# Causal attention followed by a top-2 routed gated MLP with normalisation

A Trainium2 kernel in raw Bass, and a series of changes to it. Each change is traced through the code, then its result is given.

The kernel runs four batches of 16 row tiles, with one instruction stream per engine and semaphores as the only order between engines. The tensor engine projects `g` into PSUM banks 0 to 3, and `score` later uses the same banks for score chunks of at most 512 keys. The vector engine takes row maxima, the scalar engine exponentiates, and the probabilities are turned and multiplied with `v` into bank `ATTN`. Most products are sums of three float32r products of high and low parts in `split_product`. A second stage reads `x1_scratch` back through the two slots of `x1_in`, turns the tiles on the tensor engine, and accumulates gated activations in bank `ACC`, from which rows `0:E` of the output are formed.

## The inputs

The reference program's inputs, by name, type and shape:

~~~text
L0_attn_x: float32 [4, 2048, 512]
L0_attn_qkv: float32 [512, 1536]
L0_attn_o_proj: float32 [512, 512]
L0_attn_gamma: float32 [512]
L0_attn_beta: float32 [512]
L0_ffn_w1: float32 [512, 512]
L0_ffn_w3: float32 [512, 512]
L0_ffn_w2: float32 [512, 512]
L0_ffn_wr: float32 [8, 512]
~~~

## The kernel

This version passes the check below. Parts that the changes do not touch are left out, as marked.

~~~python
from contextlib import ExitStack
import concourse.bass as bass
from concourse import mybir
from concourse.alu_op_type import AluOpType as ALU
F32 = mybir.dt.float32
F32R = mybir.dt.float32r
BF16 = mybir.dt.bfloat16
U32 = mybir.dt.uint32
ACT = mybir.ActivationFunctionType
AX = mybir.AxisListType
P = 128
D = 512
DC = D // P
EPS = 1e-5
MASKED = -3.0e38
E = 8
TOP_K = 2
DMA = 16
def attention_mlp(nc, x, wq_t, wk_t, wv_t, wo, gamma, beta, w1_t, w3_t, w2_t, wr_t, out):
    B, S = 4, x.shape[0] // 4
    TILES = S // P
    GROUP = 4
    GROUPS = TILES // GROUP
    SCALE = float(D) ** -0.5
    def chunks(t):
        return t // GROUP + 1
    def key_start(t, c):
        return GROUP * P * c - (P if c == chunks(t) - 1 and t % GROUP == 0 and t else 0)
    def width(t, c):
        return (key_start(t, c + 1) if c + 1 < chunks(t) else (t + 1) * P) - key_start(t, c)
    SLOTS = 4
    USES = TILES // SLOTS
    BEFORE = [sum(chunks(u) for u in range(t)) for t in range(TILES + 1)]
    CHUNKS = BEFORE[TILES]
    x1_scratch = nc.dram_tensor("x1_scratch", [B * S, D], F32, kind="Internal").ap()
    with ExitStack() as whole:
        def sb(name, shape, dt=F32, ctx=whole):
            return ctx.enter_context(nc.sbuf_tensor(name, shape, dt))
        def sem(name):
            return whole.enter_context(nc.semaphore(name))
        psum = whole.enter_context(nc.psum_tensor("psum", [P, 8, 512], F32))
        ident = sb("ident", [P, P])
        ident_bf = sb("ident_bf", [P, P], BF16)
        mask_bf = sb("mask_bf", [P, P], BF16)
        unused = sb("unused", [P, 1])
        minus_half = sb("minus_half", [P, 2])
# ... lines 47 to 88 left out
        ATTN = 6
        XBANK = 7
# ... lines 91 to 94 left out
        PARTS = (slice(0, 1), slice(1, DC))
# ... lines 96 to 127 left out
        x_variance = sem("x_variance")
        x_rstd = sem("x_rstd")
        x_shift = sem("x_shift")
        variance_ready = sem("variance_ready")
        rstd_ready = sem("rstd_ready")
        shift_ready = sem("shift_ready")
        own = sem("own")
        PAIRS = TILES // 2
        FIRST_PAIRS = 3
        PEELED = 2
        XUNITS = 4
        def turn_bank(n):
            return TURN0 + n % 2
        TURNS = []
        for t in range(TILES):
            if t < GROUP:
                TURNS.append(("v", t))
            if t % GROUP == GROUP - 1 and t + 1 < TILES:
                TURNS += [("v", t + 1 + j) for j in range(GROUP)]
            TURNS += [("p", t, c) for c in range(chunks(t))]
        def turn_use(t, c):
            return TURNS.index(("p", t, c))
        def v_use(tile):
            return TURNS.index(("v", tile))
        NG = B * S // (GROUP * P)
        stage2 = ExitStack()
        whole.enter_context(stage2)
        x1_in = sb("x1_in", [P, 2, GROUP, D], F32, stage2)
        x1t_hi = sb("x1t_hi", [P, DC, GROUP * P], F32R, stage2)
        x1t_lo = sb("x1t_lo", [P, DC, GROUP * P], F32R, stage2)
        h1_hi = sb("h1_hi", [P, DC, GROUP * P], F32R, stage2)
        h1_lo = sb("h1_lo", [P, DC, GROUP * P], F32R, stage2)
        wr_s = sb("wr_s", [P, DC, P], F32R, stage2)
        gates_s = sb("gates_s", [P, GROUP, P], F32R, stage2)
        h2_hi = sb("h2_hi", [P, 2, D], F32R, stage2)
        h2_lo = sb("h2_lo", [P, 2, D], F32R, stage2)
        wr_raw = sb("wr_raw", [P, DC, E], F32, stage2)
        taken = 2 * GROUP * D + 4 * DC * GROUP * P + DC * P + GROUP * P + 4 * D + DC * E
        sb("not_yet_free", [P, 2 * DC * S - taken + (1 + SLOTS) * D + 64], F32, stage2)
        act_f = sb("act_f", [P, 2, D], F32, stage2)
        logits_t = sb("logits_t", [P, GROUP * P], F32, stage2)
        fold_rows = sb("fold_rows", [P, P], F32, stage2)
        expert_f = sb("expert_f", [P, GROUP, E], F32, stage2)
        euler = sb("euler", [P, GROUP, E], F32, stage2)
        logits = sb("logits", [P, GROUP, E], F32, stage2)
        lmax = sb("lmax", [P, GROUP], F32, stage2)
        shifted = sb("shifted", [P, GROUP, E], F32, stage2)
        expo = sb("expo", [P, GROUP, E], F32, stage2)
        esum = sb("esum", [P, GROUP], F32, stage2)
        erec = sb("erec", [P, GROUP], F32, stage2)
        route = sb("route", [P, GROUP, E], F32, stage2)
        best = sb("best", [P, GROUP, 8], F32, stage2)
        best_at = sb("best_at", [P, GROUP, 8], U32, stage2)
        best_at_f = sb("best_at_f", [P, GROUP, 8], F32, stage2)
        chosen = sb("chosen", [P, TOP_K, GROUP, E], F32, stage2)
        picked = sb("picked", [P, GROUP, E], F32, stage2)
        kept = sb("kept", [P, GROUP, E], F32, stage2)
        ksum = sb("ksum", [P, GROUP], F32, stage2)
        krec = sb("krec", [P, GROUP], F32, stage2)
        gate_f = sb("gate_f", [P, GROUP, E], F32, stage2)
        w2_sb = sb("w2_sb", [P, DC, D], F32, stage2)
        acc_sb = sb("acc_sb", [P, D], F32, stage2)
        acc_t = sb("acc_t", [P, DC, P], F32, stage2)
        rows = sb("rows", [E, D], F32, stage2)
        rows_out = sb("rows_out", [E, D], F32, stage2)
        rstats = sb("rstats", [E, 6], F32, stage2)
        rmeanvar = sb("rmeanvar", [E, 2], F32, stage2)
        rvar_eps = sb("rvar_eps", [E, 1], F32, stage2)
        rrstd = sb("rrstd", [E, 1], F32, stage2)
        LOGIT = 4
        LOGIT_T = 5
        ACC = 7
        FINAL = 6
# ... lines 201 to 211 left out
        wr_split = sem("wr_split")
        x1_loaded = [sem(f"x1_loaded{i}") for i in range(2)]
        x1_turned = sem("x1_turned")
        x1t_hi_ready = sem("x1t_hi_ready")
# ... lines 216 to 222 left out
        logits_product = sem("logits_product")
        logits_copied = sem("logits_copied")
        logits_turned = sem("logits_turned")
        logits_shifted = sem("logits_shifted")
        exp_ready = sem("exp_ready")
        gates_ready = sem("gates_ready")
        gated = sem("gated")
        rown = sem("rown")
        acc_done = sem("acc_done")
        acc_copied = sem("acc_copied")
        acc_turned = sem("acc_turned")
        acc_t_ready = sem("acc_t_ready")
        rows_product = sem("rows_product")
        rows_loaded = sem("rows_loaded")
        rows_variance = sem("rows_variance")
        rows_rstd = sem("rows_rstd")
        rows_ready = sem("rows_ready")
        rows_stored = sem("rows_stored")
        def fold_bank(n):
            return n if n < 7 else 3
        def h2_bank(n):
            return (n + 2) % 4
        def split_product(pe, bank, ws, w_lo, ms, m_lo_, first, last, n=512):
            o = psum[:, bank, 0:n]
            pe.matmul(o, ws, ms, start=first, stop=False, skip_group_check=True)
            pe.matmul(o, w_lo, ms, start=False, stop=False, skip_group_check=True)
            return pe.matmul(o, ws, m_lo_, start=False, stop=last, skip_group_check=True)
        block = whole.enter_context(nc.Block())
        start_at_one = [*out_stored, out_ready, shift_ready, xt_ready, affine_ready, probs_turned, pv_done, probs_ready, pt_ready,
                        attn_read, h2_ready, h1_hi_ready, h2_hi_ready, logits_copied]
        @block.sync
        def _(sp):
            for s in start_at_one:
                sp.sem_inc(s, 1)
            weights = [w.rearrange("(c p) n -> p c n", p=P) for w in (wq_t, wk_t, wv_t, wo)]
            for pair in range(2):
                for part, c in enumerate(PARTS):
                    for i in (2 * pair, 2 * pair + 1):
                        sp.dma_start(raw[i][:, c, :], weights[i][:, c, :]).then_inc(weights_loaded[i][part], DMA)
                if pair == 0:
                    sp.dma_start(gamma_sb[:], gamma).then_inc(affine_loaded, DMA)
                    sp.dma_start(beta_sb[:], beta).then_inc(affine_loaded, DMA)
            def store_x1(b, t):
                sp.wait_ge(x1_ready, b * TILES + t + 1)
                sp.dma_start(x1_scratch[bass.ds(b * S + t * P, P), :], tok[:, t % SLOTS, :]).then_inc(x1_stored[t % SLOTS], DMA)
            def store_out(b, t):
                sp.wait_ge(out_ready, 1 + b * TILES + t + 1)
                sp.dma_start(out[bass.ds(b * S + t * P, P), :], tok[:, t % SLOTS, :]).then_inc(out_stored[t % SLOTS], DMA)
            def tile(b, t, before=True):
                slot = t % SLOTS
                sp.wait_ge(out_stored[slot], 1 + (b * USES + t // SLOTS) * DMA)
                sp.dma_start(tok[:, slot, :], x[bass.ds(b * S + t * P, P), :]).then_inc(res_loaded[slot], DMA)
                if t >= 2:
                    store_x1(b, t - 2)
                elif before:
                    store_x1(b - 1, TILES + t - 2)
                if t >= 3:
                    store_out(b, t - 3)
                elif before:
                    store_out(b - 1, TILES + t - 3)
            for t in range(3):
                tile(0, t, before=False)
            with sp.Fori(0, B - 1) as b:
                for t in range(3, TILES):
                    tile(b, t)
                for t in range(3):
                    tile(b + 1, t)
            for t in range(3, TILES):
                tile(B - 1, t)
            for t in range(TILES - 2, TILES):
                store_x1(B - 1, t)
            for t in range(TILES - 3, TILES - 1):
                store_out(B - 1, t)
            for i in range(SLOTS):
                sp.wait_ge(x1_stored[i], B * USES * DMA)
            sp.wait_ge(pv_done, 1 + B * CHUNKS)
            sp.dma_start(w2_sb[:], w2_t.rearrange("(c p) n -> p c n", p=P)).then_inc(w2_loaded, DMA)
            sp.dma_start(rows[:], x1_scratch[0:E, :]).then_inc(rows_loaded, DMA)
            with sp.Fori(1, NG // 2) as h:
                for s in range(2):
                    sp.wait_ge(x1_turned, (2 * h - 1 + s) * DC)
                    sp.dma_start(x1_in[:, s], x1_scratch[bass.ds((2 * h + s) * 512, 512), :].rearrange("(t p) d -> p t d", p=P)).then_inc(x1_loaded[s], DMA)
            store_out(B - 1, TILES - 1)
            sp.wait_ge(rows_ready, 1)
            for i in range(SLOTS):
                sp.wait_ge(out_stored[i], 1 + B * USES * DMA)
            sp.dma_start(out[0:E, :], rows_out[:]).then_inc(rows_stored, DMA)
            sp.wait_ge(rows_stored, DMA)
        @block.gpsimd
        def _(pool):
            pool.memset(ident[:], 0.0).then_inc(consts_memset, 1)
            pool.memset(ident_bf[:], 0.0).then_inc(consts_memset, 1)
            pool.memset(mask_bf[:], 0.0).then_inc(consts_memset, 1)
            pool.wait_ge(consts_memset, 3)
            for m in (ident, ident_bf):
                pool.affine_select(out=m[:], in_=m[:], compare_op=ALU.not_equal, fill=1.0, base=0,
                                   pattern=[[-1, P]], channel_multiplier=1).then_inc(consts_ready, 1)
            pool.affine_select(out=mask_bf[:], in_=mask_bf[:], compare_op=ALU.is_ge, fill=MASKED, base=0,
                               pattern=[[-1, P]], channel_multiplier=1).then_inc(consts_ready, 1)
            pool.memset(minus_half[:], -0.5).then_inc(small_consts_ready, 1)
            pool.memset(minus_one[:], -1.0).then_inc(small_consts_ready, 1)
            pool.memset(eps[:], EPS).then_inc(small_consts_ready, 1)
            pool.wait_ge(small_consts_ready, 3)
            def scale_and_shift(a, z, rooted, roots_before, done):
                o = slice(0, z - a)
                pool.tensor_tensor(var_eps[:, a:z], meanvar[:, a:z, 1], eps[:, o], ALU.add).then_inc(rooted, 1)
                pool.tensor_tensor(minus_mean[:, a:z], meanvar[:, a:z, 0], minus_one[:, o], ALU.mult).then_inc(rooted, 1)
                pool.wait_ge(rooted, roots_before + 2)
                pool.tensor_tensor(rstd[:, a:z], var_eps[:, a:z], minus_half[:, o], ALU.pow).then_inc(rooted, 1)
                pool.wait_ge(rooted, roots_before + 3)
                pool.tensor_tensor(shift[:, a:z], minus_mean[:, a:z], rstd[:, a:z], ALU.mult).then_inc(done, 1)
            def norm_x(b, pair):
                n = b * PAIRS + pair
                pool.wait_ge(x_variance, n + 1)
                scale_and_shift(2, 4, x_rstd, n * 3, x_shift)
            def norm_behind(b, t, a=0, z=2):
                n = b * TILES + t
                pool.wait_ge(variance_ready, n + 1)
                if z == 2:
                    pool.wait_ge(out_ready, 1 + n - 1)
                scale_and_shift(a, z, rstd_ready, n * 3, shift_ready)
            def tile(b, t, last=False, before=True):
                g, k = t // GROUP, t % GROUP
                pool.wait_ge(res_loaded[t % SLOTS], (b * USES + t // SLOTS + 1) * DMA)
# ... lines 347 to 362 left out
            def batch(b, last):
                for t in range(PEELED, TILES):
                    tile(b, t, last)
                if not last:
                    for t in range(PEELED):
                        tile(b + 1, t)
            for pair in range(FIRST_PAIRS):
                norm_x(0, pair)
            for t in range(PEELED):
                tile(0, t, before=False)
            with pool.Fori(0, B - 1) as b:
                batch(b, False)
            batch(B - 1, True)
            pool.wait_ge(scores_ready, B * CHUNKS)
            for buffer in (wr_s, gates_s, h2_hi, h2_lo):
# ... lines 378 to 386 left out
            pool.iota(expert_f[:], pattern=[[0, GROUP], [1, E]], base=0, channel_multiplier=0,
                      allow_small_or_imprecise_dtypes=True).then_inc(iota_ready, 1)
            pool.memset(euler[:], 2.718281828459045).then_inc(euler_ready, 1)
            pool.wait_ge(euler_ready, 1)
            norm_behind(B - 1, TILES - 1)
            def exp(i):
                pool.wait_ge(logits_shifted, i + 1)
                pool.tensor_tensor(expo[:], euler[:], shifted[:], ALU.pow).then_inc(exp_ready, 1)
# ... lines 395 to 401 left out
        def _(act):
            def weights_to_hi(pair, chunks_=range(DC)):
                for c in chunks_:
                    for i in (2 * pair, 2 * pair + 1):
                        act.wait_ge(weights_loaded[i][min(c, 1)], DMA)
                        act.activation(raw_hi[i][:, c, :], raw[i][:, c, :], ACT.Copy).then_inc(weights_hi, 1)
            def fold_to_hi(pair):
                for n in range(pair * DC, (pair + 1) * DC):
                    act.wait_ge(fold_done, n + 1)
                    act.activation((m_hi, wvo_hi)[pair][:, n % DC, :], psum[:, fold_bank(n), :], ACT.Copy).then_inc(fold_hi, 1)
            def load_x(b, pair):
                for slot in range(2):
                    act.dma_start(xin[:, slot, :], x[bass.ds(b * S + (2 * pair + slot) * P, P), :]).then_inc(x_loaded[slot], DMA)
            def turn_x(b, g, u, more=True):
                n = g * XUNITS + u
                act.wait_ge(xt_ready, 1 + b * (GROUPS * XUNITS) + n)
# ... lines 418 to 428 left out
            def project_g(b, g):
                for j in range(DC):
                    act.wait_ge(g_projected, b * (GROUPS * DC) + g * DC + j + 1)
                    act.activation(g_hi[:, j, :], psum[:, j, :], ACT.Copy).then_inc(g_hi_ready, 1)
            def normalise(slot, o, y):
                return act.activation(o, y, ACT.Identity, bias=shift[:, slot:slot + 1], scale=rstd[:, slot:slot + 1])
            def norm_x(b, pair):
                act.wait_ge(x_shift, b * PAIRS + pair + 1)
                normalise(2, xin[:, 0, :], xin[:, 0, :])
                normalise(3, xin[:, 1, :], xin[:, 1, :]).then_inc(x_normed, 1)
            def norm_behind(b, t, slots=(0, 1)):
# ... lines 440 to 443 left out
                if 1 in slots:
                    slot = (t - 1) % SLOTS
                    act.wait_ge(x1_stored[slot], (b * USES + (t - 1) // SLOTS + 1) * DMA)
                    y = tok[:, slot, :]
                    normalise(1, y, y).then_inc(out_ready, 1)
            def project_v(b, tile):
                act.wait_ge(v_projected, b * TILES + tile + 1)
                act.activation(v_hi[:, tile, :], psum[:, turn_bank(v_use(tile)), :], ACT.Copy).then_inc(v_hi_ready, 1)
            def exp(b, t, c):
                if c == 0:
                    act.wait_ge(bias_ready, b * TILES + t + 1)
                w, at = width(t, c), key_start(t, c)
                if t:
                    overlap = [u for u in range(chunks(t - 1)) if key_start(t - 1, u) < at + w]
                    act.wait_ge(probs_turned, 1 + b * CHUNKS + BEFORE[t - 1] + overlap[-1] + 1)
                act.activation(probs[:, at:at + w], psum[:, c, 0:w], ACT.Exp, bias=bias[:, t % 2:t % 2 + 1],
                               scale=SCALE, accum_out=sums4[:, t % 2, c:c + 1]).then_inc(probs_ready, 1)
            def exp_first(b):
                act.wait_ge(bias_ready, (b + 1) * TILES + 1)
                act.wait_ge(probs_turned, 1 + b * CHUNKS + BEFORE[TILES - 1] + 1)
                w = width(0, 0)
                act.activation(probs[:, 0:w], psum[:, 0, 0:w], ACT.Exp, bias=bias[:, 0:1],
                               scale=SCALE, accum_out=sums4[:, 0, 0:1]).then_inc(probs_ready, 1)
            def turn_probs(b, t, c):
                n = BEFORE[t] + c
                act.wait_ge(probs_turned, 1 + b * CHUNKS + n + 1)
                act.wait_ge(pv_done, 1 + b * CHUNKS + max(n - 1, 0))
                w = width(t, c)
                act.activation(pt_hi[:, n % 2, 0:w], psum[:, turn_bank(turn_use(t, c)), 0:w], ACT.Copy).then_inc(pt_hi_ready, 1)
            def load_w13(j):
                for n in (j, j + 1):
                    w = (w1_t, w3_t)[n // DC]
                    act.dma_start(xin[:, n % 2, :], w[n % DC * P:(n % DC + 1) * P, :]).then_inc(w13_loaded[n % 2], DMA)
            def split_w13(j):
                for n in (j, j + 1):
                    act.wait_ge(w13_loaded[n % 2], (n // 2 + 1) * DMA)
                    act.activation((w1_hi, w3_hi)[n // DC][:, n % DC, :], xin[:, n % 2, :], ACT.Copy).then_inc(w13_hi, 1)
            def tile(b, t, last=False, before=True):
                g, k = t // GROUP, t % GROUP
                more = g + 1 < GROUPS
                n_next = chunks(t + 1) if t + 1 < TILES else 0
                turn_probs(b, t, 0)
                if more and k == 0:
                    turn_x(b, g + 1, 0)
                if chunks(t) > 1:
                    turn_probs(b, t, 1)
                if more and k == 0:
# ... lines 491 to 497 left out
                if more and k == 1:
                    norm_x(b, 2 * (g + 1) + 1)
                for c in range(max(chunks(t), n_next)):
                    if c >= 2 and c < chunks(t):
                        turn_probs(b, t, c)
                    if more and k == 2 and c == chunks(t) - 1:
                        turn_x(b, g + 1, 3, more=not (last and g + 2 == GROUPS))
                    if c < n_next:
# ... lines 506 to 542 left out
                if last and t == TILES - 2:
# ... lines 544 to 546 left out
                    for i in range(2):
                        act.dma_start(x1_in[:, i], x1_scratch[i * 512:(i + 1) * 512, :].rearrange("(t p) d -> p t d", p=P)).then_inc(x1_loaded[i], DMA)
                    act.dma_start(wr_raw[:], wr_t.rearrange("(c p) n -> p c n", p=P)).then_inc(wr_loaded, DMA)
            def batch(b, last):
                for t in range(PEELED, TILES):
                    tile(b, t, last)
                if not last:
                    for t in range(PEELED):
                        tile(b + 1, t)
# ... lines 556 to 575 left out
            for t in range(PEELED):
                tile(0, t, before=False)
            with act.Fori(0, B - 1) as b:
                batch(b, False)
            batch(B - 1, True)
            def turn_x1(i, c):
                act.wait_ge(x1_turned, i * DC + c + 1)
                act.activation(x1t_hi[:, c, :], psum[:, c, :], ACT.Copy).then_inc(x1t_hi_ready, 1)
            def silu(bank, n, hi, done):
                act.activation(act_f[:, n % 2, :], psum[:, bank, :], ACT.Silu)
                act.activation(hi, psum[:, bank, :], ACT.Silu).then_inc(done, 1)
# ... lines 587 to 621 left out
        def _(dve):
            def carry_wait():
                dve.memset(unused[:], 0.0)
            def weights_to_lo(pair, chunks_=range(DC)):
                for c in chunks_:
                    for k in range(2):
                        i = 2 * pair + k
                        dve.wait_ge(weights_hi, pair * 2 * DC + 2 * c + k + 1)
                        dve.tensor_tensor(raw_lo[i][:, c, :], raw[i][:, c, :], raw_hi[i][:, c, :], ALU.subtract).then_inc(weights_split, 1)
            def fold_to_lo(pair):
                hi, lo = ((m_hi, m_lo), (wvo_hi, wvo_lo))[pair]
                for n in range(pair * DC, (pair + 1) * DC):
                    dve.wait_ge(fold_hi, n + 1)
                    dve.tensor_tensor(lo[:, n % DC, :], psum[:, fold_bank(n), :], hi[:, n % DC, :], ALU.subtract).then_inc(fold_split, 1)
            FIRST_OWN = FIRST_PAIRS + 1 + 8
            OWN = PAIRS + TILES + TILES * 3 + (TILES - GROUP)
            count, last_own = [0], [0]
            at_batch = [0]
            def mine(instruction):
                instruction.then_inc(own, 1)
                count[0] += 1
                dve.wait_ge(own, at_batch[0] * OWN + count[0])
            def statistics(rows_of, a, z, requested):
                for s in range(a, z):
                    done = dve.bn_stats(stats[:, s, :], rows_of(s))
                mine(done)
                carry_wait()
                for s in range(a, z):
                    done = dve.bn_aggr(meanvar[:, s, :], stats[:, s, :])
                done.then_inc(requested, 1)
            def norm_x(b, pair):
                for s in range(2):
                    dve.wait_ge(x_loaded[s], b * (TILES // 2 * DMA) + (pair + 1) * DMA)
                statistics(lambda s: xin[:, s - 2, :], 2, 4, x_variance)
# ... lines 656 to 665 left out
            def split_g(b, g):
                for j in range(DC):
                    dve.wait_ge(g_hi_ready, b * (GROUPS * DC) + g * DC + j + 1)
                    dve.tensor_tensor(g_lo[:, j, :], psum[:, j, :], g_hi[:, j, :], ALU.subtract).then_inc(g_ready, 1)
            def split_v(b, tile):
                dve.wait_ge(v_hi_ready, b * TILES + tile + 1)
                dve.tensor_tensor(v_lo[:, tile, :], psum[:, turn_bank(v_use(tile)), :], v_hi[:, tile, :],
                                  ALU.subtract).then_inc(v_ready, 1)
            def split_probs(b, t, c):
                n, w = BEFORE[t] + c, width(t, c)
                dve.wait_ge(pt_hi_ready, b * CHUNKS + n + 1)
                dve.tensor_tensor(pt_lo[:, n % 2, 0:w], psum[:, turn_bank(turn_use(t, c)), 0:w],
                                  pt_hi[:, n % 2, 0:w], ALU.subtract).then_inc(pt_ready, 1)
            def chunk_max(b, t, c):
                dve.wait_ge(scores_ready, b * CHUNKS + BEFORE[t] + c + 1)
                return dve.tensor_reduce((rowmax if chunks(t) == 1 else rowmax4)[:, c:c + 1], psum[:, c, 0:width(t, c)], AX.X, ALU.max)
            def row_bias(b, t):
                mine(chunk_max(b, t, chunks(t) - 1))
                if chunks(t) > 1:
                    mine(dve.tensor_reduce(rowmax[:], rowmax4[:, 0:chunks(t)], AX.X, ALU.max))
                dve.tensor_scalar(bias[:, t % 2:t % 2 + 1], rowmax[:], -SCALE, None, ALU.mult).then_inc(bias_ready, 1)
            def row_sum(b, t):
                dve.wait_ge(probs_ready, 1 + b * CHUNKS + BEFORE[t + 1])
                mine(dve.tensor_reduce(rowsum[:], sums4[:, t % 2, 0:chunks(t)], AX.X, ALU.add))
                mine(dve.reciprocal(rinv[:, t % 2:t % 2 + 1], rowsum[:]))
            def residual(b, t):
                dve.wait_ge(pv_done, 1 + b * CHUNKS + BEFORE[t + 1])
                dve.wait_ge(res_doubled, b * TILES + t + 1)
                y = tok[:, t % SLOTS, :]
                dve.scalar_tensor_tensor(out=y, in0=psum[:, ATTN, :], scalar=rinv[:, t % 2:t % 2 + 1], in1=y,
                                         op0=ALU.mult, op1=ALU.add).then_inc(attn_read, 1)
            def norm_behind(b, t, a=0, z=2):
                if z == 2:
                    dve.wait_ge(shift_ready, 1 + b * TILES + t)
                    dve.wait_ge(x1_ready, b * TILES + t)
                if a == 0:
                    dve.wait_ge(attn_read, 1 + b * TILES + t + 1)
                statistics(lambda s: tok[:, (t - s) % SLOTS, :], a, z, variance_ready)
            def split_w13(j):
                for n in (j, j + 1):
                    dve.wait_ge(w13_hi, n + 1)
                    dve.tensor_tensor((w1_lo, w3_lo)[n // DC][:, n % DC, :], xin[:, n % 2, :], (w1_hi, w3_hi)[n // DC][:, n % DC, :],
                                      ALU.subtract).then_inc(w13_split, 1)
            def tile(b, t, last=False, before=True):
                g, k = t // GROUP, t % GROUP
                more = g + 1 < GROUPS
                if t:
                    residual(b, t - 1)
                if t + 1 < TILES:
                    for c in range(chunks(t + 1) - 1):
                        chunk_max(b, t + 1, c)
                split_probs(b, t, 0)
# ... lines 718 to 721 left out
                row_sum(b, t)
                if chunks(t) > 1:
                    split_probs(b, t, 1)
                if more and k == 0:
# ... lines 726 to 744 left out
                if t == TILES - 1 and not last:
                    split_x(b + 1, 0, 3)
                if chunks(t) > 2:
                    split_probs(b, t, 2)
                if t == TILES - 1 and not last:
                    split_g(b + 1, 0)
                if chunks(t) > 3:
                    split_probs(b, t, 3)
                if t == TILES - 1 and last:
# ... lines 754 to 785 left out
            def split_wr():
                dve.wait_ge(zeros_ready, 4)
                dve.wait_ge(wr_loaded, DMA)
                dve.tensor_copy(wr_s[:, :, 0:E], wr_raw[:]).then_inc(wr_hi, 1)
                dve.wait_ge(wr_hi, 1)
                dve.tensor_tensor(wr_s[:, :, E:2 * E], wr_raw[:], wr_s[:, :, 0:E], ALU.subtract).then_inc(wr_split, 1)
            def split_first_x1():
                for c in range(DC):
                    dve.wait_ge(x1t_hi_ready, c + 1)
                    dve.tensor_tensor(x1t_lo[:, c, :], psum[:, c, :], x1t_hi[:, c, :], ALU.subtract).then_inc(x1t_ready, 1)
# ... lines 796 to 812 left out
            for t in range(PEELED):
                tile(0, t, before=False)
            assert count[0] == FIRST_OWN
            with dve.Fori(0, B - 1) as b:
                batch(b, False)
            batch(B - 1, True)
            dve.wait_ge(iota_ready, 1)
            ROUTE = 15
            def group(i, last):
                count = [0]
                def mine(instruction):
                    instruction.then_inc(rown, 1)
                    count[0] += 1
                    dve.wait_ge(rown, i * ROUTE + count[0])
                def spread(a):
                    return a.unsqueeze(2).to_broadcast([P, GROUP, E])
                def split_x1(c):
                    dve.wait_ge(x1t_hi_ready, (i + 1) * DC + c + 1)
                    dve.tensor_tensor(x1t_lo[:, c, :], psum[:, c, :], x1t_hi[:, c, :], ALU.subtract).then_inc(x1t_ready, 1)
                def split_h2(n):
                    dve.wait_ge(h2_hi_ready, 1 + i * 4 + n + 1)
                    dve.tensor_tensor(h2_lo[:, n % 2, :], act_f[:, n % 2, :], h2_hi[:, n % 2, :], ALU.subtract).then_inc(h2_ready, 1)
                def split_h1(n):
                    dve.wait_ge(h1_hi_ready, 1 + i * 4 + n + 1)
                    dve.tensor_tensor(h1_lo[:, n, :], act_f[:, n % 2, :], h1_hi[:, n, :], ALU.subtract).then_inc(h1_ready, 1)
                dve.wait_ge(logits_product, i + 1)
                dve.tensor_copy(logits_t[:], psum[:, LOGIT, :]).then_inc(logits_copied, 1)
# ... lines 840 to 883 left out
            with dve.Fori(0, NG - 1) as i:
                group(i, False)
            at_batch[0], count[0] = B - 1, last_own[0]
            norm_behind(B, 0, 1, 2)
            group(NG - 1, True)
            dve.wait_ge(rows_loaded, DMA)
            dve.wait_ge(rows_product, 1)
# ... lines 891 to 901 left out
        def _(pe):
# ... lines 903 to 914 left out
            def turn_x(b, g, u):
# ... lines 916 to 924 left out
                last.then_inc(x_turned, 1)
            def project_g(b, g, first=False):
                pe.wait_ge(probs_ready, 1 + b * CHUNKS + BEFORE[GROUP * g])
                at = slice(GROUP * g * P, GROUP * (g + 1) * P)
# ... lines 929 to 933 left out
                        cols = slice(j * P, (j + 1) * P)
                        for c in (2 * half, 2 * half + 1):
                            last = split_product(pe, j, m_hi[:, c, cols], m_lo[:, c, cols],
                                                 xt_hi[:, c, at], xt_lo[:, c, at], c == 0, c == DC - 1)
                        if half == 1:
                            last.then_inc(g_projected, 1)
            def project_v(b, tile):
                n = v_use(tile)
                free_turn_bank(b, n)
                at = slice(tile * P, (tile + 1) * P)
                for c in range(DC):
                    last = split_product(pe, turn_bank(n), xt_hi[:, c, at], xt_lo[:, c, at],
                                         wvo_hi[:, c, :], wvo_lo[:, c, :], c == 0, c == DC - 1)
                last.then_inc(v_projected, 1)
            def free_turn_bank(b, n):
                if n < 2:
                    pe.wait_ge(pt_ready, 1 + b * CHUNKS)
                elif TURNS[n - 2][0] == "v":
                    pe.wait_ge(v_ready, b * TILES + TURNS[n - 2][1] + 1)
                else:
                    _, t, c = TURNS[n - 2]
                    pe.wait_ge(pt_ready, 1 + b * CHUNKS + BEFORE[t] + c + 1)
            def score(b, t, c):
                pe.wait_ge(probs_ready, 1 + b * CHUNKS + (min(BEFORE[t - 1] + c + 1, BEFORE[t]) if t else 0))
                w = width(t, c)
                q = slice(t % GROUP * P, (t % GROUP + 1) * P)
                keys = slice(key_start(t, c), key_start(t, c) + w)
                for k in range(DC):
                    if c == 0 and t % GROUP == 0:
                        pe.wait_ge(g_ready, b * (GROUPS * DC) + (t // GROUP) * DC + k + 1)
                    last = split_product(pe, c, g_hi[:, k, q], g_lo[:, k, q], xt_hi[:, k, keys], xt_lo[:, k, keys],
                                         k == 0, k == DC - 1, w)
                    if k == 0 and c == chunks(t) - 1:
                        pe.matmul(psum[:, c, w - P:w], ident_bf[:], mask_bf[:], start=False, stop=False, skip_group_check=True)
                last.then_inc(scores_ready, 1)
            def turn_probs(b, t, c):
                n = turn_use(t, c)
                pe.wait_ge(probs_ready, 1 + b * CHUNKS + BEFORE[t] + c + 1)
                free_turn_bank(b, n)
                for k in range(width(t, c) // P):
                    last = pe.transpose(psum[:, turn_bank(n), k * P:(k + 1) * P],
                                        probs[:, key_start(t, c) + k * P:key_start(t, c) + (k + 1) * P], ident[:])
                last.then_inc(probs_turned, 1)
            def attend(b, t, c):
                n = BEFORE[t] + c
                if c == 0:
                    pe.wait_ge(attn_read, 1 + b * TILES + t)
                    if t < GROUP or t % GROUP == 0:
                        pe.wait_ge(v_ready, b * TILES + (t + 1 if t < GROUP else t + GROUP))
                pe.wait_ge(pt_ready, 1 + b * CHUNKS + n + 1)
                blocks = width(t, c) // P
                for k in range(blocks):
                    at = slice(k * P, (k + 1) * P)
                    key = key_start(t, c) // P + k
                    last = split_product(pe, ATTN, pt_hi[:, n % 2, at], pt_lo[:, n % 2, at], v_hi[:, key, :], v_lo[:, key, :],
                                         key == 0, c == chunks(t) - 1 and k == blocks - 1)
                last.then_inc(pv_done, 1)
            def tile(b, t, last=False, before=True):
                g, k = t // GROUP, t % GROUP
                more = g + 1 < GROUPS
                if t + 1 < TILES:
                    for c in range(chunks(t + 1) - 1):
                        score(b, t + 1, c)
                turn_probs(b, t, 0)
                if more and k == 0:
                    turn_x(b, g + 1, 0)
                if t + 1 < TILES:
                    score(b, t + 1, chunks(t + 1) - 1)
                if more and k == 0:
                    turn_x(b, g + 1, 1)
# ... lines 1004 to 1009 left out
                if t + 1 < GROUP:
                    project_v(b, t + 1)
                for c in range(chunks(t)):
                    if c + 1 < chunks(t):
                        turn_probs(b, t, c + 1)
                    if more and k == 2 and c == chunks(t) - 1:
                        turn_x(b, g + 1, 3)
                    if c == 1 and t == TILES - 2 and not last:
# ... lines 1018 to 1030 left out
            def batch(b, last):
                for t in range(PEELED, TILES):
                    tile(b, t, last)
                if not last:
                    project_v(b + 1, 0)
                    for t in range(PEELED):
                        tile(b + 1, t)
# ... lines 1038 to 1045 left out
            fold_weights(1, range(1, DC))
            project_g(0, 0, first=True)
            score(0, 0, 0)
            project_v(0, 0)
            for t in range(PEELED):
                tile(0, t, before=False)
            with pe.Fori(0, B - 1) as b:
                batch(b, False)
            batch(B - 1, True)
            def turn_x1(slot, c):
                for t in range(GROUP):
                    last = pe.transpose(psum[:, c, t * P:(t + 1) * P], x1_in[:, slot, t, c * P:(c + 1) * P], ident[:])
                last.then_inc(x1_turned, 1)
            def gate(i, n, before=False):
                if n == 0:
                    pe.wait_ge(gates_ready, 2 * i + 2)
                pe.wait_ge(h2_ready, 1 + i * 4 + (0 if before else n + 1))
                pe.matmul(psum[:, ACC, :], gates_s[:, n, :], h2_hi[:, n % 2, :], start=False, stop=False, skip_group_check=True)
                pe.matmul(psum[:, ACC, :], gates_s[:, n, :], h2_lo[:, n % 2, :], start=False, stop=False, skip_group_check=True).then_inc(gated, 1)
            def group(i, last_group, parity):
                pe.wait_ge(logits_copied, 1 + i)
                for c in range(DC):
                    pe.wait_ge(x1t_ready, i * DC + c + 1)
                    pe.matmul(psum[:, LOGIT, :], wr_s[:, c, :], x1t_hi[:, c, :], start=(c == 0), stop=False)
                    last = pe.matmul(psum[:, LOGIT, :], wr_s[:, c, :], x1t_lo[:, c, :], start=False, stop=(c == DC - 1))
                last.then_inc(logits_product, 1)
                for n in range(DC):
# ... lines 1073 to 1078 left out
                    if n == 0:
                        gate(i, 3, before=True)
                        pe.wait_ge(logits_copied, 1 + i + 1)
                        for t in range(GROUP):
                            last = pe.transpose(psum[:, LOGIT_T, t * P:(t + 1) * P], logits_t[:, t * P:(t + 1) * P], ident[:])
                        last.then_inc(logits_turned, 1)
                if not last_group:
                    pe.wait_ge(x1_loaded[1 - parity], loads(parity))
                    for c in range(2):
                        pe.wait_ge(h1_hi_ready, 1 + i * 4 + c + 1)
                        turn_x1(1 - parity, c)
                for n in range(GROUP):
# ... lines 1091 to 1095 left out
                    for c in range(DC):
                        if n == 0:
                            pe.wait_ge(h1_ready, i * 4 + c + 1)
                        if n >= 2 and c == 1:
                            gate(i, n - 2)
                        last = split_product(pe, h2_bank(n), h1_hi[:, c, at], h1_lo[:, c, at], w3_hi[:, c, :], w3_lo[:, c, :], c == 0, c == DC - 1)
                    last.then_inc(h2_product, 1)
                    if n == 2 and not last_group:
# ... lines 1104 to 1106 left out
                gate(i, 2)
            pe.wait_ge(x1_loaded[0], DMA)
            pe.wait_ge(probs_ready, 1 + B * CHUNKS)
            for c in range(DC):
                turn_x1(0, c)
            pe.wait_ge(zeros_ready, 4)
            pe.matmul(psum[:, ACC, :], gates_s[:, 0, :], h2_hi[:, 0, :], start=True, stop=False, skip_group_check=True)
            pe.wait_ge(fold_ready, 1)
            pe.wait_ge(wr_split, 1)
            pe.wait_ge(w13_split, 2 * DC)
            with pe.Fori(0, NG // 2 - 1) as h:
                for parity in range(2):
                    def loads(parity_):
                        return h * DMA + (1 + parity_) * DMA
                    group(2 * h + parity, False, parity)
            def loads(parity_):
                return (NG // 2) * DMA
            group(NG - 2, False, 0)
            group(NG - 1, True, 1)
            gate(NG - 1, 3)
            pe.drain().then_inc(acc_done, 1)
            pe.wait_ge(acc_copied, 1)
            pe.wait_ge(h2_hi_ready, 1 + NG * 4)
            for c in range(DC):
                pe.matmul(psum[:, c, 0:P], acc_sb[:, c * P:(c + 1) * P], fold_rows[:], start=True, stop=True).then_inc(acc_turned, 1)
            pe.wait_ge(w2_loaded, DMA)
            for c in range(DC):
# ... lines 1134 to 1136 left out
def kernel(L0_attn_x, L0_attn_qkv, L0_attn_o_proj, L0_attn_gamma, L0_attn_beta, L0_ffn_w1, L0_ffn_w3, L0_ffn_w2, L0_ffn_wr):
# ... lines 1138 to 1155 left out
    arrays = {f"in_{k}": np.ascontiguousarray(a) for k, a in arrays.items()}
    nc = bacc.Bacc("TRN2", target_bir_lowering=False, num_devices=1)
    args = [nc.dram_tensor(k, a.shape, mybir.dt.from_np(a.dtype), kind="ExternalInput").ap() for k, a in arrays.items()]
    out = nc.dram_tensor("out_dram", arrays["in_x"].shape, F32, kind="ExternalOutput").ap()
# ... lines 1160 to 1163 left out
~~~

## The check

Each version is built for the chip and then run in the instruction-level simulator with its race detector on. The run must end, and the outputs must be finite and agree with the reference within bounds. A version can fail by a data race (a PSUM bank conflict among them), a semaphore race, a deadlock, NaN or inf, wrong values, a read of memory that it has not written, or a refusal by the build. The simulator fills memory that was never written with NaN and refuses most reads of bytes that still belong to an earlier tile.

## Change 1, to the kernel above

~~~diff
--- before.py
+++ after.py
@@ -958,13 +958,14 @@
                 w = width(t, c)
                 q = slice(t % GROUP * P, (t % GROUP + 1) * P)
                 keys = slice(key_start(t, c), key_start(t, c) + w)
+                diagonal = c == chunks(t) - 1
                 for k in range(DC):
                     if c == 0 and t % GROUP == 0:
                         pe.wait_ge(g_ready, b * (GROUPS * DC) + (t // GROUP) * DC + k + 1)
+                    if diagonal and k == 0:
+                        pe.matmul(psum[:, c, w - P:w], ident_bf[:], mask_bf[:], start=True, stop=False, skip_group_check=True)
                     last = split_product(pe, c, g_hi[:, k, q], g_lo[:, k, q], xt_hi[:, k, keys], xt_lo[:, k, keys],
-                                         k == 0, k == DC - 1, w)
-                    if k == 0 and c == chunks(t) - 1:
-                        pe.matmul(psum[:, c, w - P:w], ident_bf[:], mask_bf[:], start=False, stop=False, skip_group_check=True)
+                                         k == 0 and not diagonal, k == DC - 1, w)
                 last.then_inc(scores_ready, 1)
             def turn_probs(b, t, c):
                 n = turn_use(t, c)
~~~

The change issues the mask product of a diagonal chunk in `score` ahead of the score products, gives it `start=True`, and starts the first `split_product` of that chunk with `start=False`. Two things are to be checked: whether columns `0:w - P` of bank `c` are overwritten rather than added to by the first score product, and whether the mask survives in columns `w - P:w` until `scores_ready` is raised.

In a diagonal chunk `k == 0 and not diagonal` is false, so the mask product is the only one with `start=True`. Its output `psum[:, c, w - P:w]` covers 128 partitions. The Trainium skill's PSUM page says such a product clears the written bits of the whole 2 KiB bank in every quadrant it writes, then sets them on its own columns. With `t = 3`, `w` is 512: the first score matmul finds columns 0:384 clear and overwrites them, and finds 384:512 set and adds. With `t = 0`, `w` is 128 and no column lies ahead of the mask.

After the mask come 12 matmuls of the chunk, all with `start=False`, and nothing else writes the bank before `last.then_inc(scores_ready, 1)`. Matmuls complete in program order, so every product adds onto the mask.

The mask also enters a free bank, since it stands behind the same `probs_ready` and `g_ready` waits as the first score product did. For `t = 0` it follows the `g_ready` wait for `k = 0`, which `split_g` satisfies after reading bank 0. For `t` of 4, 8 and 12 the diagonal chunk is 1, 2 or 3, and `score(t, 0)` has already passed all four waits.

Verdict: it passes the check.

Result: the version passed the check.

## Change 2, on top of change 1

~~~diff
--- before.py
+++ after.py
@@ -959,11 +959,11 @@
                 q = slice(t % GROUP * P, (t % GROUP + 1) * P)
                 keys = slice(key_start(t, c), key_start(t, c) + w)
                 diagonal = c == chunks(t) - 1
+                if diagonal:
+                    pe.matmul(psum[:, c, w - P:w], ident_bf[:], mask_bf[:], start=True, stop=False, skip_group_check=True)
                 for k in range(DC):
                     if c == 0 and t % GROUP == 0:
                         pe.wait_ge(g_ready, b * (GROUPS * DC) + (t // GROUP) * DC + k + 1)
-                    if diagonal and k == 0:
-                        pe.matmul(psum[:, c, w - P:w], ident_bf[:], mask_bf[:], start=True, stop=False, skip_group_check=True)
                     last = split_product(pe, c, g_hi[:, k, q], g_lo[:, k, q], xt_hi[:, k, keys], xt_lo[:, k, keys],
                                          k == 0 and not diagonal, k == DC - 1, w)
                 last.then_inc(scores_ready, 1)
~~~

The change moves the mask product of a diagonal chunk in `score` out of the loop over `k`, so that it is issued before the loop's `g_ready` waits. Two things are to be checked: whether `split_g` has finished reading bank `c` when the mask product writes it, for `t == 0` included, and whether the `probs_ready` wait covers the earlier scores' readers of that bank.

`project_g` on the tensor engine fills banks 0 to 3. The scalar engine copies `psum[:, j, :]` into `g_hi` after `g_projected`, and `split_g` reads the same bank once more before it raises `g_ready`. For `t` of 4, 8 and 12 the diagonal chunk is 1, 2 or 3, and `score(t, 0)`, earlier in the queue, has passed four `g_ready` waits. For `t = 0`, `chunks(0)` is 1, so chunk 0 is itself diagonal and the mask product now stands ahead of all four of its `g_ready` waits.

The remaining wait is `probs_ready` at `1 + b * CHUNKS + 0`. For later tiles it counts the `exp` calls that read the bank, and those follow `chunk_max` through `bias_ready`. It counts no reader of `g`. In batch 0 it asks for 1, which `start_at_one` supplies at the start.

So after `project_g(0, 0, first=True)` the mask product writes columns 0:128 of bank 0 while the scalar engine's copy into `g_hi[:, 0, :]` waits only for `g_projected` at 1. No line orders that write and that read of one bank, and the mask can also replace `g` before it is copied.

Verdict: it fails with a data race.

Result: the version failed with a data race.

~~~text
PsumBankConflict: PSUM bank conflict (core 0): Activation READ(psum) and the earlier PE WRITE(psum) both use PSUM bank 0, partitions 0-31, and nothing orders them: the earlier instruction is PE instruction #161 and engine Activation is only synchronized with PE instructions through #142. Two engines may not access one 2048-byte PSUM bank within the same 32-partition quadrant at the same time, reads included and whether or not their bytes overlap (here partitions 0-127 on PE and 0-127 on Activation): the bank is one single-ported RAM per partition and the hardware does not arbitrate. On trn2 the NEFF runs to completion and NRT reports TRAINIUM_NC_ERROR_TYPE_PSUM_COLLISION (NRT_EXEC_COMPLETED_WITH_ERR, code 1004), a colliding read can return corrupted data and a colliding Activation or DVE write is mostly dropped; measured for every pairing of a PE write, an Activation read or write and a DVE read or write in one block, clean across quadrants and across banks. Order the two with a semaphore wait, or put them on different banks. (neuron-cc's scheduler fences such pairs, in a pass concourse does not run; Tile serializes the accesses to each PSUM bank.)
[cut]
~~~

## Change 3, to the kernel above

~~~diff
--- before.py
+++ after.py
@@ -247,6 +247,13 @@
             pe.matmul(o, ws, ms, start=first, stop=False, skip_group_check=True)
             pe.matmul(o, w_lo, ms, start=False, stop=False, skip_group_check=True)
             return pe.matmul(o, ws, m_lo_, start=False, stop=last, skip_group_check=True)
+        QUADRANTS, LANES = 4, 32
+        LOADS = QUADRANTS * DMA
+        def load_x1(engine, slot, first_row):
+            rows_of = x1_scratch[bass.ds(first_row, GROUP * P), :].rearrange("(t j) (c q i) -> q j c t i", j=LANES, q=QUADRANTS, i=LANES)
+            for q in range(QUADRANTS):
+                engine.dma_start(x1_in[q * LANES:(q + 1) * LANES, slot].rearrange("j c (t i) -> j c t i", i=LANES),
+                                 rows_of[q]).then_inc(x1_loaded[slot], DMA)
         block = whole.enter_context(nc.Block())
         start_at_one = [*out_stored, out_ready, shift_ready, xt_ready, affine_ready, probs_turned, pv_done, probs_ready, pt_ready,
                         attn_read, h2_ready, h1_hi_ready, h2_hi_ready, logits_copied]
@@ -301,7 +308,7 @@
             with sp.Fori(1, NG // 2) as h:
                 for s in range(2):
                     sp.wait_ge(x1_turned, (2 * h - 1 + s) * DC)
-                    sp.dma_start(x1_in[:, s], x1_scratch[bass.ds((2 * h + s) * 512, 512), :].rearrange("(t p) d -> p t d", p=P)).then_inc(x1_loaded[s], DMA)
+                    load_x1(sp, s, (2 * h + s) * (GROUP * P))
             store_out(B - 1, TILES - 1)
             sp.wait_ge(rows_ready, 1)
             for i in range(SLOTS):
~~~

The change adds a helper `load_x1` that fills a slot of `x1_in` with four block-rearranged DMAs, and calls it in the sync engine's loop. Two things are to be checked: whether the counts that the tensor engine awaits on `x1_loaded` through `loads` mean that all DMAs of the slot have landed, and whether the arrangement in `x1_in` is the one that `turn_x1` reads.

The scalar engine's first loads stay as printed: one DMA per slot, which brings `x1_loaded[0]` and `x1_loaded[1]` to 16. Each `load_x1` call issues four DMAs that each add `DMA`, so at `h = 1` slot 0 climbs from 16 to 80. The tensor engine's counts are unchanged: `loads` returns `h * DMA + (1 + parity_) * DMA`. At `h = 0` and `parity` 1 the wait is on `x1_loaded[0]` for 32.

A count of 32 is 16 increments into a refill that makes 64. The Trainium skill's DMA page states that DMAs in flight on one semaphore can fill each other's counts, so 32 need not mean even that one quarter has landed. `turn_x1(0, c)` then reads all 128 partitions of slot 0 while later quarters are still being written.

The arrangement is a second fault. `load_x1` puts row `t * 32 + j`, column `c * 128 + q * 32 + i` at partition `q * 32 + j`, whereas `turn_x1` takes partition `p` of block `t` as row `t * 128 + p`. That shows only in values; the unsafe wait comes ahead of the first turn of such data.

Verdict: it fails with a semaphore race.

Result: the version failed with a semaphore race.

~~~text
SemaphoreRace: PE (I-8697) waits for semaphore $173 x1_loaded0 >= 32, which can be met by SP (I-485) (incremented it to 32) and also by SP (I-500) (incremented it to 80): on hardware the wait may pass after either.
~~~
